# A change to a kernel

A Trainium2 kernel in raw Bass. Each change is traced through the code before it is run; then its result is given, and at the end why.

## The inputs

From the reference program:

~~~python
kernel_name = 'mk_recurrent_d1_jaxref_r2_c3c93b'
_drawn_inputs = setup_inputs
def setup_inputs(seed: int=0):
    np.random.seed(seed)
    _w = jnp.asarray
    def _L0_attn_setup():
        import jax, jax.numpy as jnp
        import numpy as np
        B, S, D, O = (8, 1024, 512, 512)
        key = jax.random.key(seed)
        k_in, k_a, k_bc = jax.random.split(key, 3)
        inputs = jax.random.normal(k_in, (B, S, D), dtype=jnp.float32)
        A = jax.random.uniform(k_a, (D,), minval=-0.99, maxval=0.99, dtype=jnp.float32)
        BC = jax.random.normal(k_bc, (D, O), dtype=jnp.float32) / D
        return {'inputs': inputs, 'A': A, 'BC': BC}
    _L0_attn_in = _L0_attn_setup()
    def _L0_ffn_setup():
        import jax, jax.numpy as jnp
        import numpy as np
        B, S, H, E = (2, 4096, 512, 8)
        SCALE = 0.5
        key = jax.random.key(seed)
        k1, k2 = jax.random.split(key)
        x = jax.random.normal(k1, (B, S, H), dtype=jnp.float32)
        gate_w = jax.random.normal(k2, (E, H), dtype=jnp.float32) * 0.02
        coeff = SCALE * (1.0 + 0.05 * jnp.arange(E, dtype=jnp.float32))
        expert_w = coeff[:, None, None] * jnp.eye(H, dtype=jnp.float32)
        return {'x': x, 'gate_w': gate_w, 'expert_w': expert_w}
    _L0_ffn_in = _L0_ffn_setup()
    _d = {'L0_attn_inputs': _L0_attn_in['inputs'], 'L0_attn_A': _L0_attn_in['A'], 'L0_attn_BC': _L0_attn_in['BC'], 'L0_ffn_gate_w': _L0_ffn_in['gate_w'], 'L0_ffn_expert_w': _L0_ffn_in['expert_w']}
    _x0 = _d['L0_attn_inputs']
    _d['L0_attn_inputs'] = jax.random.normal(jax.random.fold_in(jax.random.key(seed), 1), (4, 2048, 512), dtype=_x0.dtype)
    del _x0
    return _d
def setup_inputs(seed=0):
    import zlib
    import numpy as np
    out = dict(_drawn_inputs(seed))
    spreads = {}
    factors = {}
    for name, (base, spread) in spreads.items():
        noise = np.random.default_rng([zlib.crc32(name.encode()), seed]).standard_normal(out[name].shape)
        drawn = base * np.exp(spread * noise) if base else spread * noise
        out[name] = jnp.asarray(drawn.astype(out[name].dtype))
    for name, factor in factors.items():
        out[name] = (out[name] * factor).astype(out[name].dtype)
    return out
~~~

## The kernel

This version passes the check below. Parts that the changes do not touch are left out, as marked.

~~~python
from contextlib import ExitStack
import numpy as np
import concourse.bass as bass
from concourse import mybir
ALU = mybir.AluOpType
ACT = mybir.ActivationFunctionType
AX = mybir.AxisListType
F32 = mybir.dt.float32
F32R = mybir.dt.float32r
BF16 = mybir.dt.bfloat16
I32 = mybir.dt.int32
P = 128
EPS = 1e-5
def bass_recurrent_routed(nc, x_in, a_in, bc_in, gate_in, expert_in, out):
    BATCH, SEQ, D = x_in.shape
    E = gate_in.shape[0]
    O = bc_in.shape[1]
    TOKENS = BATCH * SEQ
    CH = D // P
    TPG = 2
    GT = TPG * P
    GROUPS = TOKENS // GT
    GPB = SEQ // GT
    BLOCKS = E * CH
    TILES = TOKENS // P + E - 1
    XR = 4
    WR = 2
    RR = 6
    OR = 3
    LOOPS = TILES // RR - 1
    PAD = 16
    ROW = D + O + PAD
    LINE = 16
    COLS = P // CH
    TROWS = E * TOKENS // P + 8
    FILL = 256
    NEW = GT // P
    PLANNED = -(-TILES // 16) * 16
    LATE = 1
    FIRST = 4
    SIDE = 2
    Q = 32
    LAST = (GROUPS - 1) % 2
    EMPTY = TOKENS
    assert D == O and BLOCKS == GROUPS and CH == 4 and WR == 2 and GPB % 4 == 0 and GROUPS % 4 == 0
    rows = nc.dram_tensor("token_rows", (TOKENS, ROW), F32).ap()
    table = nc.dram_tensor("slot_table", (TROWS, P * LINE), I32).ap()
# ... lines 48 to 54 left out
    out_flat = out.rearrange("b s d -> (b s) d")
    w_e = expert_in.rearrange("e (f i r) (j q) -> e f j r i q", i=CH, r=Q, q=P)
    with ExitStack() as ctx:
        def sb(name, shape, dt):
            return ctx.enter_context(nc.sbuf_tensor(name, shape, dt))
        def sem(name):
            return ctx.enter_context(nc.semaphore(name))
# ... lines 62 to 66 left out
        a_col = sb("a_col", [P, CH], F32)
        split = sb("split", [P, 2, 2, CH * GT], F32R)
        xnt = sb("xnt", [P, CH, GT], F32)
        SIZES = {"x": XR * TPG * D, "hs": 2 * CH * GT, "s": 2 * TPG * (O + PAD), "w": WR * D}
        work = sb("work", [P, sum(SIZES.values())], F32)
        at = dict(zip(SIZES, np.cumsum([0, *SIZES.values()]).tolist()))
        def part(start, *shape):
            flat = work[:, start:start + int(np.prod(shape))]
            names = "abcd"[:len(shape)]
            if len(shape) == 1:
                return flat
            return flat.rearrange(f"p ({' '.join(names)}) -> p {' '.join(names)}", **dict(zip(names, shape)))
        x_sb = part(at["x"], XR, TPG, D)
        hs = part(at["hs"], 2, CH, GT)
# ... lines 81 to 88 left out
        o_sb = part(RR * ROW + 2 * D, OR, O)
        plan_at = RR * ROW + 2 * D + OR * O
        slot_tok = part(plan_at, TILES).bitcast(I32)
        assert plan_at >= at["w"] and plan_at + TILES <= sum(SIZES.values())
        blk_i = part(FIRST * ROW, P * LINE).bitcast(I32).rearrange("p (q w) -> p q w", w=LINE)
        assert FIRST * ROW >= 2 * TPG * D
        plan = xnt[:, :, :].rearrange("p c n -> p (c n)")
        sums_at = P + TILES * (E + 1)
        blk_f = plan[:, 0:P]
        past = plan[0:1, P:P + TILES * E].rearrange("p (j e) -> p j e", e=E)
        e_row_f = plan[0:1, P + TILES * E:sums_at]
        def sums(i, n=1):
            return plan[:, sums_at + i * E:sums_at + (i + n) * E]
        tile_i = sums(0, 2).rearrange("p (i e) -> p i e", i=2).bitcast(I32)
# ... lines 103 to 107 left out
        done2_n = sums(6 + FIRST, FIRST).rearrange("p (j e) -> p j e", j=FIRST)
        pick2 = sums(6 + 2 * FIRST, FIRST).rearrange("p (j i) -> p i j", j=FIRST)
        slot2 = sums(6 + 3 * FIRST, 1)[:, 0:FIRST].bitcast(I32)
        ids2_at = sums_at + (7 + 3 * FIRST) * E
        ids2 = plan[:, ids2_at:ids2_at + FIRST * LINE].bitcast(I32).rearrange("p (j w) -> p j w", w=LINE)
        assert ids2_at + FIRST * LINE <= CH * GT and FIRST <= E
        x2_hi = [split[:, v, 0, 0:D] for v in range(2)]
        x2_lo = [split[:, v, 1, 0:D] for v in range(2)]
        ident = sb("ident", [P, P], F32)
        before = sb("before", [P, P], BF16)
# ... lines 118 to 120 left out
        e_row = sb("e_row", [1, TILES], I32)
        score_sb = sb("score_sb", [P, GT], F32)
        score = sb("score", [P, TPG, E], F32)
# ... lines 124 to 135 left out
        top = sb("top", [P, TPG], F32)
        ranked = sb("ranked", [P, TPG, E], F32)
        first = sb("first", [P, TPG], F32)
        onehot = sb("onehot", [P, 2, TPG, E], BF16)
# ... lines 140 to 143 left out
        j_row = sb("j_row", [1, TILES], F32)
        j_first = sb("j_first", [P, FIRST], F32)
        slot_first = sb("slot_first", [P, FIRST], F32)
        pick = sb("pick", [P, 4], F32)
        blk_row = sb("blk_row", [P, 1], I32)
        def bank(name, n=1):
            return ctx.enter_context(nc.psum_tensor(name, [P, n, 512], F32))
        ps_xt = bank("ps_xt", 2)
# ... lines 152 to 155 left out
        USED = (CH - 1) * COLS + E
# ... lines 157 to 161 left out
        bank_score = ps_gate[:, 0, P + USED + E:P + USED + E + TPG * E].rearrange("p (t e) -> p t e", t=TPG)
        part_ps = ps_gate[:, 0, TPG * P:TPG * P + GT]
        slot_ps = ps_gate[:, 0, TPG * P:TPG * P + P]
# ... lines 165 to 183 left out
        blk_loaded = sem("blk_loaded")
# ... lines 185 to 208 left out
        lo_done = sem("lo_done")
# ... lines 210 to 216 left out
        gate_step = sem("gate_step")
# ... lines 218 to 223 left out
        wt_done = sem("wt_done")
# ... lines 225 to 230 left out
        blk_f_ready = sem("blk_f_ready")
        slot_turned = sem("slot_turned")
        slot_tok_ready = sem("slot_tok_ready")
        xn2_ready = sem("xn2_ready")
        x2_done = sem("x2_done")
        x2_hi_done = sem("x2_hi_done")
        x2_lo_done = sem("x2_lo_done")
        z_done = sem("z_done")
        silu_done = sem("silu_done")
        prod_done = sem("prod_done")
        o_ready = sem("o_ready")
        block = ctx.enter_context(nc.Block())
        def rounds(U, it, c, ring):
            return (U // ring) * it + c // ring
        def wait(engine, semaphore, count):
            if not (isinstance(count, int) and count <= 0):
                engine.wait_ge(semaphore, count)
        def block_of(whole, e, c):
            f = c % CH
            return whole[:, bass.ds(CH * (e + c // CH), CH), f * P:(f + 1) * P]
        @block.sync
        def _(sp):
            def load_x(it, c):
                nc.sync.dma_start(x_sb[:, c % XR], x_g[4 * it + c]).then_inc(x_loaded[c % XR], 16)
            def next_x(it, c):
                sp.wait_ge(xt_done, 4 * it + c + 1)
                load_x(it, c + XR)
            def copy_x(it, c):
                nc.sync.dma_start(rows_g[4 * it + c][:, :, 0:D], x_g[4 * it + c]).then_inc(x_copied, 16)
            def store_x(it, c):
                sp.wait_ge(x_loaded[c % XR], 16 * (rounds(4, it, c, XR) + 1))
                nc.sync.dma_start(rows_g[4 * it + c][:, :, 0:D], x_sb[:, c % XR]).then_inc(x_stored[c % XR], 16)
            def store_s(it, c):
                sp.wait_ge(s_taken, TPG * (4 * it + c + 1))
                sp.wait_ge(mv_taken, 4 * it + c + 1)
                nc.sync.dma_start(rows_g[4 * it + c][:, :, D:D + O + PAD], s_out[:, c % 2]).then_inc(s_stored[c % 2], 16)
            def empty(it, c):
                wait(sp, table_empty[c % 2], 16 * rounds(4, it, c, 2))
                nc.sync.dma_start(table_g[4 * it + c], empty_ids[0:NEW * P * LINE // FILL].unsqueeze(1).to_broadcast(
                    [NEW * P * LINE // FILL, E, FILL])).then_inc(table_empty[c % 2], 16)
            def load_w(it, c):
                wait(sp, wt_done, 4 * it + c - WR + 1)
                for j in range(CH):
                    nc.sync.dma_start(w_stage[Q * j:Q * (j + 1), c % WR].rearrange("r (i q) -> r i q", i=CH),
                                      w_e[it + c // CH, c % CH, j]).then_inc(w_loaded[c % WR], 16)
# ... lines 276 to 314 left out
        def _(pool):
# ... lines 316 to 344 left out
            def add_identity(it, c):
                f = Q * (c % CH)
                w = w_stage[:, c % WR, 0:Q]
                diagonal = bass.AP(w.tensor, w.offset, [w.ap[0], (P + Q, CH), (1, Q)])
                pool.wait_ge(w_loaded[c % WR], 16 * CH * (rounds(4, it, c, WR) + 1))
                nc.gpsimd.tensor_tensor(diagonal, diagonal, ident[:, f:f + Q].unsqueeze(1).to_broadcast([P, CH, Q]),
                                        ALU.add).then_inc(w_ready, 1)
            def count(it, c):
                pool.wait_ge(onehot_ready, 4 * it + c + 1)
                wait(pool, rank_done, 4 * it + c)
                wait(pool, seen_ready, 4 * it + c)
                nc.gpsimd.tensor_tensor(seen[:, (c + 1) % 2], seen[:, c % 2], onehot[:, c % 2],
                                        ALU.add).then_inc(seen_ready, 1)
            def low_part(it, c):
                pool.wait_ge(hi_done, 4 * it + c + 1)
                wait(pool, s_done, TPG * (4 * it + c - 1))
                nc.gpsimd.tensor_tensor(hs_lo[c % 2], hs[:, c % 2], hs_hi[c % 2],
                                        ALU.subtract).then_inc(lo_done, 1)
            def ids_of(u):
                return token_id[:, u].rearrange("p t w -> p (t w)")
            def next_ids(it, c):
                v = c % 2
                wait(pool, id_stored[v], 32 * rounds(4, it, c, 2))
                nc.gpsimd.tensor_tensor(ids_of(v), ids_of(v), id_step[:, 0:1].to_broadcast([P, TPG * LINE]),
                                        ALU.add).then_inc(id_ready, 1)
            def scatter_ids(it, c):
                u = c % 4
                pool.wait_ge(table_empty[c % 2], 16 * (rounds(4, it, c, 2) + 1))
                pool.wait_ge(id_ready, 4 * it + c + 1)
                pool.wait_ge(slot_ready, 4 * it + c + 1)
                for t in range(TPG):
                    nc.gpsimd.indirect_dma_start(
                        out=table_flat, out_offset=bass.IndirectOffsetOnAxis(ap=slot_id[:, u, t:t + 1], axis=0),
                        in_=token_id[:, c % 2, t], in_offset=None,
                        bounds_check=E * TOKENS - 1, oob_is_err=False).then_inc(id_stored[c % 2], 16)
            pool.wait_ge(bc_loaded, 16)
            nc.gpsimd.tensor_copy(bc_hi[:, SIDE:], bc_raw[:, SIDE:]).then_inc(bc_last_hi, 1)
            low_part(0, 0)
            pool.wait_ge(bc_lo_done, 2)
            nc.gpsimd.memset(s_out[:, :, :, O + 2:], 0.0).then_inc(pad_ready, 1)
            next_ids(0, 0)
            add_identity(0, 0)
            def group(it, c, left=2):
                count(it, c)
                if left >= 1:
                    low_part(it, c + 1)
                    next_ids(it, c + 1)
                scatter_ids(it, c)
                if left >= 1:
                    add_identity(it, c + 1)
# ... lines 395 to 402 left out
            for v in range(2):
                pool.wait_ge(id_stored[v], 32 * (GROUPS // 2))
            def first_ids(j):
                pool.wait_ge(slot2_ready, 1)
                nc.gpsimd.indirect_dma_start(
                    out=ids2[:, j], out_offset=None, in_=table_flat,
                    in_offset=bass.IndirectOffsetOnAxis(ap=slot2[:, j:j + 1], axis=0),
                    bounds_check=TROWS * P - 1, oob_is_err=False).then_inc(ids2_loaded[j], 16)
            def all_ids():
                pool.wait_ge(blk_row_ready, 1)
                pool.wait_ge(lo_done, GROUPS)
                pool.wait_ge(end_empty, 16)
                nc.gpsimd.indirect_dma_start(
                    out=blk_i[0:PLANNED].rearrange("p q w -> p (q w)"), out_offset=None, in_=table,
                    in_offset=bass.IndirectOffsetOnAxis(ap=blk_row[0:PLANNED, 0:1], axis=0),
                    bounds_check=TROWS - 1, oob_is_err=False).then_inc(blk_loaded, 16)
            def gather(it, c):
                u = c % RR
                n = RR * it + c
                pool.wait_ge(x_copied, 16 * (XR - 1))
                for v in range(XR):
                    pool.wait_ge(x_stored[v], 16 * (GROUPS // XR - (1 if v < XR - 1 else 0)))
                if n < FIRST:
                    pool.wait_ge(ids2_loaded[n], 16)
                    tok = ids2[:, n, 0:1]
                else:
                    pool.wait_ge(slot_tok_ready, 1)
                    wait(pool, o_ready, n - RR + 1)
                    tok = slot_tok[:, n:n + 1]
                nc.gpsimd.indirect_dma_start(
                    out=row_sb[:, u], out_offset=None, in_=rows,
                    in_offset=bass.IndirectOffsetOnAxis(ap=tok, axis=0),
                    bounds_check=TOKENS - 1, oob_is_err=False).then_inc(row_loaded[u], 16)
            def scatter(it, c):
                u = c % OR
                n = RR * it + c
                pool.wait_ge(slot_tok_ready, 1)
                pool.wait_ge(o_ready, n + 1)
                nc.gpsimd.indirect_dma_start(
                    out=out_flat, out_offset=bass.IndirectOffsetOnAxis(ap=slot_tok[:, n:n + 1], axis=0),
                    in_=o_sb[:, u], in_offset=None,
                    bounds_check=TOKENS - 1, oob_is_err=False).then_inc(out_stored[u], 16)
            first_ids(0)
            first_ids(1)
            for v in range(2):
                pool.wait_ge(s_stored[v], 16 * (GROUPS // 2 + (TPG - 1 if v == LAST else 0)))
            gather(0, 0)
            first_ids(2)
            all_ids()
            gather(0, 1)
            gather(0, 2)
            first_ids(3)
            for c in range(3, RR):
                gather(0, c)
            for c in range(TILES):
                scatter(0, c)
                if c + RR < TILES:
                    gather(0, c + RR)
            for u in range(OR):
                pool.wait_ge(out_stored[u], 16 * len(range(u, TILES, OR)))
        @block.scalar
        def _(act):
            def root(it, c):
                act.wait_ge(var_ready, 4 * it + c + 1)
                wait(act, shift_ready, 4 * it + c)
                nc.scalar.activation(std2[:, :], mv[:, c % 4, :, 1], ACT.Sqrt, bias=eps_col[:, 0:1],
                                     scale=4.0).then_inc(std_ready, 1)
            def normalise(it, c, t):
                if t == 0:
                    wait(act, x_stored[c % XR], 16 * (rounds(4, it, c, XR) - (1 if c % XR < XR - 1 else 0) + 1))
                    act.wait_ge(shift_ready, 4 * it + c + 1)
                xt = x_sb[:, c % XR, t]
                nc.scalar.activation(xt, xt, ACT.Identity, bias=shift[:, c % 2, t:t + 1],
                                     scale=mv[:, c % 4, t, 1:2]).then_inc(xn_ready, 1)
            def copy_tail(it, c):
                act.wait_ge(xt_done, 4 * it + c + 1)
                wait(act, part_done, 4 * it + c)
                nc.scalar.copy(xnt[:, CH // 2:], xt_ps[:, CH // 2:]).then_inc(xnt_tail, 1)
            def copy_head(it, c):
                act.wait_ge(scan_done, CH * (4 * it + c) + CH // 2)
                nc.scalar.copy(xnt[:, :CH // 2], xt_ps[:, :CH // 2]).then_inc(xnt_head, 1)
            def copy_parts(it, c):
                act.wait_ge(part_done, 4 * it + c + 1)
                wait(act, score_done, 4 * it + c)
                nc.scalar.copy(score_sb[:, :], part_ps).then_inc(part_copied, 1)
            def high_part(it, c):
                act.wait_ge(scan_done, CH * (4 * it + c + 1))
                wait(act, s_done, TPG * (4 * it + c - 1))
                nc.scalar.copy(hs_hi[c % 2], hs[:, c % 2]).then_inc(hi_done, 1)
            def block_high(it, c):
                act.wait_ge(wt_done, 4 * it + c + 1)
                nc.scalar.copy(block_of(w_hi, it, c), w_turned).then_inc(w_hi_done, 1)
            def take_s(it, c):
                v = c % 2
                wait(act, s_stored[v], 16 * rounds(4, it, c, 2))
                nc.scalar.copy(s_out[:, v, :, O:O + 2], mv[:, c % 4]).then_inc(mv_taken, 1)
                for t in range(TPG):
                    act.wait_ge(s_done, TPG * (4 * it + c) + t + 1)
                    nc.scalar.copy(s_out[:, v, t, 0:O], ps_s[:, 2 * v + t, :]).then_inc(s_taken, 1)
# ... lines 502 to 518 left out
            def group(it, c, left=3, start=False):
                if not start:
                    block_high(0, c - 1)
                if left >= 1:
                    copy_tail(it, c + 1)
                    copy_head(it, c + 1)
                if not start:
                    take_s(it, c - 1)
                if start:
                    copy_parts(0, 1)
                if left >= 1:
                    high_part(it, c + 1)
                if left >= 2:
                    normalise(it, c + 2, 0)
                if left >= 1 and not start:
                    copy_parts(it, c + 1)
                if left >= 2:
                    normalise(it, c + 2, 1)
                if left >= 3:
                    root(it, c + 3)
# ... lines 539 to 545 left out
            def high_x2(it, c):
                act.wait_ge(x2_done, RR * it + c + 1)
                wait(act, z_done, RR * it + c - 1)
                nc.scalar.copy(x2_hi[c % 2], x2_ps[c % 2]).then_inc(x2_hi_done, 1)
            def silu(it, c):
                act.wait_ge(z_done, RR * it + c + 1)
                wait(act, prod_done, RR * it + c - 1)
                nc.scalar.activation(g_ps[c % 2], z_ps[c % 2], ACT.Silu).then_inc(silu_done, 1)
            high_x2(0, 0)
            high_x2(0, 1)
# ... lines 556 to 560 left out
        def _(dve):
            U = GPB
            def statistics(it, c, start=False):
                if start:
                    dve.wait_ge(x_first, 16)
                else:
                    dve.wait_ge(x_loaded[c % XR], 16 * (rounds(U, it, c, XR) + 1))
                for t in range(TPG):
                    if start and t == 1:
                        dve.wait_ge(x_loaded[0], 16)
                    last = nc.vector.bn_stats(stats[:, t, :], x_sb[:, c % XR, t])
                last.then_inc(stats_done, 1)
            def variance(it, c):
                for t in range(TPG):
                    last = nc.vector.bn_aggr(mv[:, c % 4, t], stats[:, t, :])
                last.then_inc(var_ready, 1)
            def scan(it, c):
                n = U * it + c
                v = c % 2
                dve.wait_ge(xt_done, n + 1)
                wait(dve, lo_done, n - 1)
                wait(dve, scan_done, CH * n)
                for k in range(CH):
                    if k == CH // 2:
                        dve.wait_ge(xnt_tail, n + 1)
                    start = 0.0 if c % GPB == 0 else hs[:, 1 - v, k, GT - 1:GT]
                    nc.vector.tensor_tensor_scan(hs[:, v, k, :], a_col[:, k:k + 1].to_broadcast([P, GT]),
                                                 xt_ps[:, k, :], start, ALU.mult, ALU.add).then_inc(scan_done, 1)
            def deviation(it, c, step):
                n = U * it + c
                m = mv[:, c % 4]
                if step == 0:
                    dve.wait_ge(std_ready, n + 1)
                    nc.vector.reciprocal(half[:, :], std2[:, :]).then_inc(dev_step, 1)
                elif step == 1:
                    dve.wait_ge(dev_step, 4 * n + 1)
                    nc.vector.scalar_tensor_tensor(half[:, :], m[:, :, 1], EPS, half[:, :], ALU.add,
                                                   ALU.mult).then_inc(dev_step, 1)
                elif step == 2:
                    dve.wait_ge(dev_step, 4 * n + 2)
                    nc.vector.scalar_tensor_tensor(std[:, :], std2[:, :], 0.25, half[:, :], ALU.mult,
                                                   ALU.add).then_inc(dev_step, 1)
                elif step == 3:
                    dve.wait_ge(dev_step, 4 * n + 3)
                    nc.vector.reciprocal(m[:, :, 1], std[:, :]).then_inc(dev_step, 1)
                else:
                    dve.wait_ge(dev_step, 4 * n + 4)
                    wait(dve, xn_ready, TPG * (n - 1))
                    nc.vector.scalar_tensor_tensor(shift[:, c % 2], m[:, :, 0], -1.0, m[:, :, 1], ALU.mult,
                                                   ALU.mult).then_inc(shift_ready, 1)
            def place(it, c, step):
                n = U * it + c
                u = c % 4
                if step == 0:
                    dve.wait_ge(rank_done, n + 1)
                    nc.vector.tensor_tensor(placed[:, :, :], rank_ps, onehot[:, c % 2], ALU.mult).then_inc(gate_step, 1)
                else:
                    dve.wait_ge(gate_step, 5 * n + 5)
                    wait(dve, id_stored[c % 2], 32 * (rounds(U, it, c, 2) - 1))
                    with nc.allow_low_precision(reason="one whole number below 2**24 and zeros: the sum is exact"):
                        nc.vector.tensor_reduce(slot_id[:, u], placed[:, :, :], AX.X, ALU.add).then_inc(slot_ready, 1)
            def route(it, c, ahead, behind=True):
                n = U * it + c
                v = c % 2
                if ahead:
                    deviation(it, c + 2, 0)
                dve.wait_ge(score_done, n + 1)
                if behind:
                    place(it, c - 1, 0)
                points = bank_score if n < 3 or n == GROUPS - 1 else score
                nc.vector.tensor_reduce(points[:, :, :], score_ps.rearrange("p t k e -> p t e k"), AX.X,
                                        ALU.add).then_inc(gate_step, 1)
                if behind:
                    place(it, c - 1, 1)
                dve.wait_ge(gate_step, 5 * n + 1)
                nc.vector.tensor_reduce(top[:, :], points[:, :, :], AX.X, ALU.max).then_inc(gate_step, 1)
                if ahead:
                    deviation(it, c + 2, 1)
                dve.wait_ge(gate_step, 5 * n + 2)
                for t in range(TPG):
                    last = nc.vector.scalar_tensor_tensor(ranked[:, t], points[:, t], top[:, t:t + 1],
                                                          prio[:, t], ALU.is_equal, ALU.mult)
                last.then_inc(gate_step, 1)
                if ahead:
                    deviation(it, c + 2, 2)
                dve.wait_ge(gate_step, 5 * n + 3)
                nc.vector.tensor_reduce(first[:, :], ranked[:, :, :], AX.X, ALU.max).then_inc(gate_step, 1)
                if ahead:
                    deviation(it, c + 2, 3)
                dve.wait_ge(gate_step, 5 * n + 4)
                wait(dve, rank_done, n - 1)
                wait(dve, seen_ready, n - 1)
                for t in range(TPG):
                    last = nc.vector.tensor_scalar(onehot[:, v, t], ranked[:, t], first[:, t:t + 1], None,
                                                   ALU.is_equal)
                last.then_inc(onehot_ready, 1)
                if ahead:
                    deviation(it, c + 2, 4)
            def turn_w(c):
                dve.wait_ge(w_ready, c + 1)
                wait(dve, w_lo_done, c)
                nc.vector.transpose(w_blocks, w_stage[:, c % WR].rearrange("p (i k r) -> p i k r", i=CH, r=Q)
                                    ).then_inc(wt_done, 1)
            def block_low(it, c):
                n = U * it + c
                dve.wait_ge(w_hi_done, n + 1)
                nc.vector.tensor_tensor(block_of(w_lo, U // CH * it, c), w_turned, block_of(w_hi, U // CH * it, c),
                                        ALU.subtract).then_inc(w_lo_done, 1)
# ... lines 669 to 689 left out
            route(0, 0, False, behind=False)
            def group(it, c, left=3, start=False):
                if left >= 1:
                    scan(it, c + 1)
                if left == 1:
                    place(it, c, 0)
                    place(it, c, 1)
                if left == 0:
                    place(it, c, 0)
                    nc.vector.tensor_scalar(tile_i[:, 0], count_ps, float(P - 1), None, ALU.add).then_inc(plan_step, 1)
                    place(it, c, 1)
                if not start and left >= 1:
                    block_low(0, c - 1)
                if start:
                    for step in range(5):
                        deviation(0, 2, step)
                if left >= 3:
                    statistics(it, c + 3)
                    dve.wait_ge(stats_done, U * it + c + 4)
                    wait(dve, mv_taken, U * it + c)
                    dve.sem_inc(mv_free, 1)
                    variance(it, c + 3)
                if left >= 1:
                    turn_w(c)
                    route(it, c + 1, left >= 3, behind=left > 1)
            for c in range(GROUPS):
                group(0, c, left=GROUPS - 1 - c, start=(c == 0))
            def step(ins, k):
                ins.then_inc(plan_step, 1)
                dve.wait_ge(plan_step, k)
# ... lines 720 to 749 left out
            block_low(0, GROUPS - 1)
            def normalise(it, c):
                row = row_sb[:, c % RR]
                dve.wait_ge(row_loaded[c % RR], 16 * (rounds(RR, it, c, RR) + 1))
                wait(dve, x2_done, RR * it + c - 1)
                nc.vector.tensor_scalar(xn2[:, c % 2].rearrange("p (k j q) -> p j k q", k=CH, q=Q),
                                        row[:, 0:D].rearrange("p (j k q) -> p j k q", k=CH, q=Q),
                                        row[:, D + O:D + O + 1], row[:, D + O + 1:D + O + 2],
                                        ALU.subtract, ALU.mult).then_inc(xn2_ready, 1)
            def low_x2(it, c):
                dve.wait_ge(x2_hi_done, RR * it + c + 1)
                nc.vector.tensor_tensor(x2_lo[c % 2], x2_ps[c % 2], x2_hi[c % 2],
                                        ALU.subtract).then_inc(x2_lo_done, 1)
            def product(it, c):
                dve.wait_ge(silu_done, RR * it + c + 1)
                wait(dve, out_stored[c % OR], 16 * rounds(RR, it, c, OR))
                nc.vector.tensor_tensor(o_sb[:, c % OR], row_sb[:, c % RR, D:D + O], g_ps[c % 2],
                                        ALU.mult).then_inc(prod_done, 1)
            def residual(it, c):
                dve.wait_ge(prod_done, RR * it + c + 1)
                nc.vector.tensor_tensor(o_sb[:, c % OR], o_sb[:, c % OR], row_sb[:, c % RR, 0:D],
                                        ALU.add).then_inc(o_ready, 1)
            def tile(it, c, ahead=3):
                if ahead >= 3:
                    normalise(it, c + 3)
                if ahead >= 2:
                    low_x2(it, c + 2)
                product(it, c)
                residual(it, c)
            normalise(0, 0)
            low_x2(0, 0)
            dve.wait_ge(blk_loaded, 16)
            nc.vector.tensor_copy(blk_f[0:PLANNED], blk_i[0:PLANNED, :, 0]).then_inc(blk_f_ready, 1)
            normalise(0, 1)
            dve.wait_ge(slot_turned, 1)
            nc.vector.tensor_copy(slot_tok[:, :], slot_ps[:, 0:TILES]).then_inc(slot_tok_ready, 1)
            low_x2(0, 1)
            normalise(0, 2)
            for c in range(TILES):
                tile(0, c, ahead=TILES - 1 - c)
        @block.tensor
        def _(pe):
            pe.wait_ge(const_ready, 17)
            def turn_x(it, c):
                wait(pe, scan_done, CH * (4 * it + c))
                wait(pe, xnt_head, 4 * it + c)
                for t in range(TPG):
                    pe.wait_ge(xn_ready, TPG * (4 * it + c) + t + 1)
                    for k in range(CH):
                        last = nc.tensor.transpose(xt_ps[:, k, t * P:(t + 1) * P],
                                                   x_sb[:, c % XR, t, k * P:(k + 1) * P], ident[:, :])
                last.then_inc(xt_done, 1)
            def score_parts(it, c, placed=False):
                pe.wait_ge(xnt_tail, 4 * it + c + 1)
                pe.wait_ge(xnt_head, 4 * it + c + 1)
                wait(pe, slot_ready, 4 * it + c - (0 if placed else 1))
                wait(pe, onehot_ready, 4 * it + c)
                for k in range(CH):
                    last = nc.tensor.matmul(part_ps[k * COLS:(k + 1) * COLS], gate_col[:, k], xnt[:, k],
                                            start=True, stop=True)
                last.then_inc(part_done, 1)
            def scores(it, c):
                pe.wait_ge(part_copied, 4 * it + c + 1)
                for t in range(TPG):
                    last = nc.tensor.transpose(turned_ps[:, t, 0:USED], score_sb[0:USED, t * P:(t + 1) * P],
                                               ident[0:USED, 0:USED])
                last.then_inc(score_done, 1)
            def ranks(it, c, counted=False):
                pe.wait_ge(onehot_ready, 4 * it + c + 1)
                wait(pe, seen_ready, 4 * it + c)
                wait(pe, slot_ready, 4 * it + c)
                nc.tensor.matmul(rank_ps, ones[:, :], e_base[:, :, :], start=True, stop=False)
                for i in range(TPG):
# ... lines 823 to 835 left out
            def product_hi(it, c, t, first=False):
                v = c % 2
                if t == 0:
                    pe.wait_ge(hi_done, 4 * it + c + 1)
                    wait(pe, s_taken, TPG * (4 * it + c - 1))
                for k in range(CH):
                    if first and t == 0 and k % SIDE == 0:
                        pe.wait_ge(bc_lo_done, k // SIDE + 1)
                    left = hs_hi[v][:, k, t * P:(t + 1) * P]
                    nc.tensor.matmul(ps_s[:, 2 * v + t], left, bc_hi[:, k], start=(k == 0), stop=False)
                    nc.tensor.matmul(ps_s[:, 2 * v + t], left, bc_lo[:, k], start=False, stop=False)
            def product_lo(it, c, t):
                v = c % 2
                pe.wait_ge(lo_done, 4 * it + c + 1)
                for k in range(CH):
                    last = nc.tensor.matmul(ps_s[:, 2 * v + t], hs_lo[v][:, k, t * P:(t + 1) * P], bc_hi[:, k],
                                            start=False, stop=(k == CH - 1))
                last.then_inc(s_done, 1)
            def keep_warm(idle_bank, times):
                for _ in range(times):
                    nc.tensor.transpose(idle_bank[:, 0:P], ident[:, :], ident[:, :])
# ... lines 857 to 867 left out
            def group(it, c, first=False):
                if first:
                    product_hi(it, c, 0, first=(c == 0))
                    turn_x(it, c + 1)
                    product_hi(it, c, 1)
                    product_lo(it, c, 0)
                    score_parts(it, c + 1)
                else:
                    turn_x(it, c + 1)
                    product_hi(it, c, 0)
                    product_hi(it, c, 1)
                    score_parts(it, c + 1)
                    product_lo(it, c, 0)
                product_lo(it, c, 1)
                scores(it, c + 1)
                ranks(it, c)
# ... lines 884 to 902 left out
            product_lo(0, GROUPS - 1, 1)
            def stay_busy(times):
                for _ in range(times):
                    nc.tensor.matmul(x2_ps[1], w_hi[:, 0, 0:P], w_hi[:, 0], start=True, stop=True)
            stay_busy(18)
            pe.wait_ge(ids2_loaded[0], 16)
            stay_busy(17)
            def turn_x2(it, c):
                v = c % 2
                pe.wait_ge(xn2_ready, RR * it + c + 1)
                wait(pe, x2_lo_done, RR * it + c - 1)
                for k in range(CH):
                    last = nc.tensor.transpose(x2_ps[v][:, k * P:(k + 1) * P], xn2[:, v, k * P:(k + 1) * P],
                                               ident[:, :])
                last.then_inc(x2_done, 1)
            def turn_slots():
                pe.wait_ge(blk_f_ready, 1)
                nc.tensor.transpose(slot_ps[:, 0:PLANNED], blk_f[0:PLANNED],
                                    ident[0:PLANNED, 0:PLANNED]).then_inc(slot_turned, 1)
            def expert(it, c, e):
                v = c % 2
                pe.wait_ge(x2_lo_done, RR * it + c + 1)
                wait(pe, silu_done, RR * it + c - 1)
                for k in range(CH):
                    hi, lo = x2_hi[v][:, k * P:(k + 1) * P], x2_lo[v][:, k * P:(k + 1) * P]
                    wh, wl = w_hi[:, e * CH + k], w_lo[:, e * CH + k]
                    nc.tensor.matmul(z_ps[v], hi, wh, start=(k == 0), stop=False)
                    nc.tensor.matmul(z_ps[v], hi, wl, start=False, stop=False)
                    last = nc.tensor.matmul(z_ps[v], lo, wh, start=False, stop=(k == CH - 1))
                    if isinstance(it, int) and it + c == 0 and k == CH - 2:
                        turn_slots()
                last.then_inc(z_done, 1)
            def tile(it, c, ahead=True):
                e = nc.tensor.value_load(e_row[0:1, bass.ds(RR * it + c, 1)], min_val=0, max_val=E - 1)
                if ahead:
                    turn_x2(it, c + 1)
                expert(it, c, e)
            pe.wait_ge(e_row_ready, 1)
            pe.wait_ge(w_lo_done, BLOCKS)
            turn_x2(0, 0)
            stay_busy(6)
            tile(0, 0, ahead=False)
            turn_x2(0, 1)
            for c in range(1, RR):
                tile(0, c)
            with pe.Fori(1, LOOPS) as it:
                for c in range(RR):
                    tile(it, c)
            for c in range(RR * LOOPS, TILES):
                tile(0, c, ahead=c + 1 < TILES)
_INS = ["L0_attn_inputs", "L0_attn_A", "L0_attn_BC", "L0_ffn_gate_w", "L0_ffn_expert_w"]
def kernel(**inputs):
    import numpy as _np
    import concourse.bacc as _bacc
    from concourse import mybir as _mybir
    from concourse.bass_utils import run_bass_kernel_spmd as _run
    nc = _bacc.Bacc("TRN2", target_bir_lowering=False, num_devices=1)
    arrays, args = {}, []
    for name in _INS:
        a = _np.ascontiguousarray(inputs[name])
        arrays[f"in_{name}_dram"] = a
        args.append(nc.dram_tensor(f"in_{name}_dram", a.shape, _mybir.dt.from_np(a.dtype), kind="ExternalInput").ap())
    shape = inputs["L0_attn_inputs"].shape
    out = nc.dram_tensor("out_0_dram", shape, _mybir.dt.float32, kind="ExternalOutput").ap()
    bass_recurrent_routed(nc, *args, out)
    r = _run(nc, [arrays], core_ids=[0])
    return r.results[0]["out_0_dram"]
~~~

## The check

Each version is built for the chip and then run in the instruction-level simulator with its race detector on. The run must end, and the outputs must be finite and agree with the reference within bounds. A version can fail by a data race, a semaphore race, a deadlock, NaN or inf, wrong values, a read of memory that it has not written, or a refusal by the build. The simulator fills memory that was never written with NaN and refuses most reads of bytes that still belong to an earlier tile. The race detector takes semaphore waits and drains, with what follows from them, as order. Queue order serves between TensorE's matmuls and transposes, except in the row-tile case below; on another engine it does not order a compute instruction's write after an earlier compute instruction's read, whatever the distance. It also counts as data races, when nothing orders them, two engines on one PSUM bank and 32-partition quadrant, reads included; two matmuls from different row tiles of one tiling mode into one bank and quadrant; and two Pool instructions in which different Q7 cores both read or both write the same 16 partitions, the cores being counted from each operand's start partition. A wait on an engine's compute instruction covers its earlier compute instructions. Most reads of SBUF or PSUM bytes last written under another tensor's name are refused, padding included.

## Change 1, to the kernel above

~~~diff
--- before.py
+++ after.py
@@ -37,7 +37,7 @@
     NEW = GT // P
     PLANNED = -(-TILES // 16) * 16
     LATE = 1
-    FIRST = 4
+    FIRST = 6
     SIDE = 2
     Q = 32
     LAST = (GROUPS - 1) % 2
@@ -67,7 +67,7 @@
         a_col = sb("a_col", [P, CH], F32)
         split = sb("split", [P, 2, 2, CH * GT], F32R)
         xnt = sb("xnt", [P, CH, GT], F32)
-        SIZES = {"x": XR * TPG * D, "hs": 2 * CH * GT, "s": 2 * TPG * (O + PAD), "w": WR * D}
+        SIZES = {"x": XR * TPG * D, "hs": 2 * CH * GT, "s": 2 * TPG * (O + PAD), "w": WR * D, "end": 32}
         work = sb("work", [P, sum(SIZES.values())], F32)
         at = dict(zip(SIZES, np.cumsum([0, *SIZES.values()]).tolist()))
         def part(start, *shape):
@@ -90,8 +90,8 @@
         plan_at = RR * ROW + 2 * D + OR * O
         slot_tok = part(plan_at, TILES).bitcast(I32)
         assert plan_at >= at["w"] and plan_at + TILES <= sum(SIZES.values())
-        blk_i = part(FIRST * ROW, P * LINE).bitcast(I32).rearrange("p (q w) -> p q w", w=LINE)
-        assert FIRST * ROW >= 2 * TPG * D
+        blk_i = part(RR * ROW + 2 * D, P * LINE).bitcast(I32).rearrange("p (q w) -> p q w", w=LINE)
+        assert FIRST == RR and RR * ROW + 2 * D >= at["s"]
         plan = xnt[:, :, :].rearrange("p c n -> p (c n)")
         sums_at = P + TILES * (E + 1)
         blk_f = plan[:, 0:P]
@@ -108,9 +108,8 @@
         done2_n = sums(6 + FIRST, FIRST).rearrange("p (j e) -> p j e", j=FIRST)
         pick2 = sums(6 + 2 * FIRST, FIRST).rearrange("p (j i) -> p i j", j=FIRST)
         slot2 = sums(6 + 3 * FIRST, 1)[:, 0:FIRST].bitcast(I32)
-        ids2_at = sums_at + (7 + 3 * FIRST) * E
-        ids2 = plan[:, ids2_at:ids2_at + FIRST * LINE].bitcast(I32).rearrange("p (j w) -> p j w", w=LINE)
-        assert ids2_at + FIRST * LINE <= CH * GT and FIRST <= E
+        assert sums_at + (7 + 3 * FIRST) * E <= CH * GT and FIRST <= E
+        ids2 = sb("ids2", [P, FIRST, LINE], I32)
         x2_hi = [split[:, v, 0, 0:D] for v in range(2)]
         x2_lo = [split[:, v, 1, 0:D] for v in range(2)]
         ident = sb("ident", [P, P], F32)
@@ -410,7 +409,7 @@
                     bounds_check=TROWS * P - 1, oob_is_err=False).then_inc(ids2_loaded[j], 16)
             def all_ids():
                 pool.wait_ge(blk_row_ready, 1)
-                pool.wait_ge(lo_done, GROUPS)
+                pool.wait_ge(wt_done, BLOCKS)
                 pool.wait_ge(end_empty, 16)
                 nc.gpsimd.indirect_dma_start(
                     out=blk_i[0:PLANNED].rearrange("p q w -> p (q w)"), out_offset=None, in_=table,
@@ -436,23 +435,25 @@
             def scatter(it, c):
                 u = c % OR
                 n = RR * it + c
-                pool.wait_ge(slot_tok_ready, 1)
+                if n >= FIRST:
+                    pool.wait_ge(slot_tok_ready, 1)
+                tok = ids2[:, n, 0:1] if n < FIRST else slot_tok[:, n:n + 1]
                 pool.wait_ge(o_ready, n + 1)
                 nc.gpsimd.indirect_dma_start(
-                    out=out_flat, out_offset=bass.IndirectOffsetOnAxis(ap=slot_tok[:, n:n + 1], axis=0),
+                    out=out_flat, out_offset=bass.IndirectOffsetOnAxis(ap=tok, axis=0),
                     in_=o_sb[:, u], in_offset=None,
                     bounds_check=TOKENS - 1, oob_is_err=False).then_inc(out_stored[u], 16)
             first_ids(0)
             first_ids(1)
             for v in range(2):
                 pool.wait_ge(s_stored[v], 16 * (GROUPS // 2 + (TPG - 1 if v == LAST else 0)))
-            gather(0, 0)
-            first_ids(2)
+            for c in range(FIRST - 2):
+                gather(0, c)
+                if c < FIRST - 3:
+                    first_ids(c + 2)
             all_ids()
-            gather(0, 1)
-            gather(0, 2)
-            first_ids(3)
-            for c in range(3, RR):
+            first_ids(FIRST - 1)
+            for c in range(FIRST - 2, FIRST):
                 gather(0, c)
             for c in range(TILES):
                 scatter(0, c)
@@ -522,11 +523,13 @@
                 if left >= 1:
                     copy_tail(it, c + 1)
                     copy_head(it, c + 1)
+                if left == 1:
+                    high_part(0, c + 1)
                 if not start:
                     take_s(it, c - 1)
                 if start:
                     copy_parts(0, 1)
-                if left >= 1:
+                if left >= 2:
                     high_part(it, c + 1)
                 if left >= 2:
                     normalise(it, c + 2, 0)
@@ -574,7 +577,7 @@
                 for t in range(TPG):
                     last = nc.vector.bn_aggr(mv[:, c % 4, t], stats[:, t, :])
                 last.then_inc(var_ready, 1)
-            def scan(it, c):
+            def scan(it, c, between=False):
                 n = U * it + c
                 v = c % 2
                 dve.wait_ge(xt_done, n + 1)
@@ -582,6 +585,9 @@
                 wait(dve, scan_done, CH * n)
                 for k in range(CH):
                     if k == CH // 2:
+                        if between:
+                            place(it, c - 1, 0)
+                            place(it, c - 1, 1)
                         dve.wait_ge(xnt_tail, n + 1)
                     start = 0.0 if c % GPB == 0 else hs[:, 1 - v, k, GT - 1:GT]
                     nc.vector.tensor_tensor_scan(hs[:, v, k, :], a_col[:, k:k + 1].to_broadcast([P, GT]),
@@ -627,7 +633,7 @@
                 dve.wait_ge(score_done, n + 1)
                 if behind:
                     place(it, c - 1, 0)
-                points = bank_score if n < 3 or n == GROUPS - 1 else score
+                points, order = (bank_score, bank_score) if n < 3 or n == GROUPS - 1 else (score, ranked)
                 nc.vector.tensor_reduce(points[:, :, :], score_ps.rearrange("p t k e -> p t e k"), AX.X,
                                         ALU.add).then_inc(gate_step, 1)
                 if behind:
@@ -638,20 +644,20 @@
                     deviation(it, c + 2, 1)
                 dve.wait_ge(gate_step, 5 * n + 2)
                 for t in range(TPG):
-                    last = nc.vector.scalar_tensor_tensor(ranked[:, t], points[:, t], top[:, t:t + 1],
+                    last = nc.vector.scalar_tensor_tensor(order[:, t], points[:, t], top[:, t:t + 1],
                                                           prio[:, t], ALU.is_equal, ALU.mult)
                 last.then_inc(gate_step, 1)
                 if ahead:
                     deviation(it, c + 2, 2)
                 dve.wait_ge(gate_step, 5 * n + 3)
-                nc.vector.tensor_reduce(first[:, :], ranked[:, :, :], AX.X, ALU.max).then_inc(gate_step, 1)
+                nc.vector.tensor_reduce(first[:, :], order[:, :, :], AX.X, ALU.max).then_inc(gate_step, 1)
                 if ahead:
                     deviation(it, c + 2, 3)
                 dve.wait_ge(gate_step, 5 * n + 4)
                 wait(dve, rank_done, n - 1)
                 wait(dve, seen_ready, n - 1)
                 for t in range(TPG):
-                    last = nc.vector.tensor_scalar(onehot[:, v, t], ranked[:, t], first[:, t:t + 1], None,
+                    last = nc.vector.tensor_scalar(onehot[:, v, t], order[:, t], first[:, t:t + 1], None,
                                                    ALU.is_equal)
                 last.then_inc(onehot_ready, 1)
                 if ahead:
@@ -690,10 +696,7 @@
             route(0, 0, False, behind=False)
             def group(it, c, left=3, start=False):
                 if left >= 1:
-                    scan(it, c + 1)
-                if left == 1:
-                    place(it, c, 0)
-                    place(it, c, 1)
+                    scan(it, c + 1, between=left == 1)
                 if left == 0:
                     place(it, c, 0)
                     nc.vector.tensor_scalar(tile_i[:, 0], count_ps, float(P - 1), None, ALU.add).then_inc(plan_step, 1)
@@ -777,16 +780,18 @@
                 product(it, c)
                 residual(it, c)
             normalise(0, 0)
+            normalise(0, 1)
             low_x2(0, 0)
-            dve.wait_ge(blk_loaded, 16)
-            nc.vector.tensor_copy(blk_f[0:PLANNED], blk_i[0:PLANNED, :, 0]).then_inc(blk_f_ready, 1)
-            normalise(0, 1)
-            dve.wait_ge(slot_turned, 1)
-            nc.vector.tensor_copy(slot_tok[:, :], slot_ps[:, 0:TILES]).then_inc(slot_tok_ready, 1)
+            normalise(0, 2)
             low_x2(0, 1)
-            normalise(0, 2)
             for c in range(TILES):
+                if c == 2:
+                    dve.wait_ge(blk_loaded, 16)
+                    nc.vector.tensor_copy(blk_f[0:PLANNED], blk_i[0:PLANNED, :, 0]).then_inc(blk_f_ready, 1)
                 tile(0, c, ahead=TILES - 1 - c)
+                if c == 2:
+                    dve.wait_ge(slot_turned, 1)
+                    nc.vector.tensor_copy(slot_tok[:, :], slot_ps[:, 0:TILES]).then_inc(slot_tok_ready, 1)
         @block.tensor
         def _(pe):
             pe.wait_ge(const_ready, 17)
@@ -929,8 +934,6 @@
                     nc.tensor.matmul(z_ps[v], hi, wh, start=(k == 0), stop=False)
                     nc.tensor.matmul(z_ps[v], hi, wl, start=False, stop=False)
                     last = nc.tensor.matmul(z_ps[v], lo, wh, start=False, stop=(k == CH - 1))
-                    if isinstance(it, int) and it + c == 0 and k == CH - 2:
-                        turn_slots()
                 last.then_inc(z_done, 1)
             def tile(it, c, ahead=True):
                 e = nc.tensor.value_load(e_row[0:1, bass.ds(RR * it + c, 1)], min_val=0, max_val=E - 1)
@@ -940,11 +943,11 @@
             pe.wait_ge(e_row_ready, 1)
             pe.wait_ge(w_lo_done, BLOCKS)
             turn_x2(0, 0)
-            stay_busy(6)
-            tile(0, 0, ahead=False)
-            turn_x2(0, 1)
-            for c in range(1, RR):
+            stay_busy(4)
+            for c in range(RR):
                 tile(0, c)
+                if c == 2:
+                    turn_slots()
             with pe.Fori(1, LOOPS) as it:
                 for c in range(RR):
                     tile(it, c)
~~~

### Trace

1. Hunks in order.
 - FIRST goes from 4 to 6.
 - SIZES gains "end": 32, so the SBUF tensor work grows.
 - blk_i moves to `part(RR * ROW + 2 * D, P * LINE)`, with a new assert.
 - ids2 becomes its own SBUF tensor [P, 6, 16] I32.
 - all_ids waits on wt_done instead of lo_done.
 - scatter takes ids2 for n < 6. The Pool start order of first_ids, gather and all_ids changes.
 - ACT: high_part(31) moves ahead of take_s(30) when left == 1.
 - DVE: place(30) moves into the middle of scan(31). route gets `order`, which is bank_score in PSUM for n < 3 and n == 31.
 - DVE tail: the blk_i to blk_f copy moves before tile 2, and the slot_tok copy after tile 2.
 - PE: turn_slots moves out of expert(0) to after tile(0, 2). stay_busy goes from 6 to 4, and the loop is plain.

2. Constants. TOKENS = 8192, GROUPS = BLOCKS = 32, TILES = 64 + 7 = 71, RR = 6, ROW = 1040, PLANNED = 80. In floats per partition, x is 0..4096, hs 4096..6144, s 6144..8256, w 8256..9280 and end 9280..9312.
 row_sb slots fill 0..6240 by the arithmetic of RR * ROW. o_sb starts at 6240 + 1024 = 7264 and holds 3 × 512, ending at 8800. slot_tok is 8800..8871. blk_i is 7264..9312, which ends exactly at the new end. The assert 7264 >= 6144 and FIRST == RR both hold.

3. plan layout. sums_at = 128 + 71 × 9 = 767. The end of the sums is 767 + 25 × 8 = 967 <= 1024, and 6 <= 8. slot2 takes 6 of 8 columns. ids2 is written only by first_ids and read only after `ids2_loaded[n]`. The SBUF growth is about 512 bytes. This part closes.

4. Does all_ids overwrite live data of the first phase? Its range covers part of s_out and all of w_stage. The Pool queue has already waited for both s_stored counts, so s_out has been read out. `pool.wait_ge(wt_done, BLOCKS)` covers the turns of w_stage. The hs region lies below 7264, so the lost lo_done wait is not needed for blk_i. Gathers 3 to 5 reach 3120..6240, over hs and the first of s. The stores of s need s_done of every group, and s_done needs lo_done, so these closed too.

5. Does anything of the second phase share blk_i's bytes? `o_sb = part(RR * ROW + 2 * D, OR, O)` is printed, unchanged, and starts at the same 7264. So o_sb slot 0 is blk_i columns q = 0..31, slot 1 is q = 32..63 and slot 2 is q = 64..95, on partitions 0..79.
 The reader of blk_i is the DVE copy `nc.vector.tensor_copy(blk_f[0:PLANNED], blk_i[0:PLANNED, :, 0])`, which now runs under `if c == 2`. The loop by hand:
 - c = 0: tile(0, 0) does normalise(3) and low_x2(2). Then product(0, 0) writes o_sb[:, 0], which is 7264..7776, and residual(0, 0) rewrites it.
 - c = 1: product and residual write o_sb[:, 1], which is 7776..8288.
 - c = 2: only here comes `dve.wait_ge(blk_loaded, 16)`, followed by the copy.

6. Could another wait order the all_ids DMA before product(0, 0)? product waits on silu_done >= 1 and on `out_stored` with count 16 × 0, which is dropped. silu_done comes from z_done, x2_lo_done, xn2_ready and row_loaded[0]. normalise(3) on the same DVE queue adds row_loaded[3].
 On Pool the issue order is gather 0, first_ids 2, gather 1, first_ids 3, gather 2, first_ids 4, gather 3, all_ids, first_ids 5, gathers 4 and 5. Gather 3 is issued before all_ids, so row_loaded[3] says nothing of it. Normalise(4), in tile 1, waits for gather 4. That gather is later than all_ids, but tile 1 comes after product(0, 0). The Trainium skill's page on DMA names the completion semaphore as the order, and blk_loaded is waited for nowhere before c == 2.
 So the DMA write of blk_i and the DVE writes of o_sb[:, 0] meet unordered on partitions 0..79.

7. The values fail on either timing. If the DMA lands first, products 0 and 1 overwrite the ids of positions q = 0..63 in each planned row before the copy, and slot_tok gets activations in place of tokens. If the DMA lands after product 0, the output rows of tile 0 or the products are replaced by ids. In the version before the change, blk_i sat at FIRST * ROW = 4160..6208, apart from o_sb.

8. Second-phase waits. Gather 6 waits for slot_tok_ready, set after DVE tile 2. Tile 2 needs rows up to normalise(5), and gather 5 is issued earlier. PE turn_slots follows tile(0, 2) and needs blk_f_ready, set after DVE tile 1. DVE slot_turned comes after residual(2), which needs z 2 from tile(0, 2). No cycle appears. The slot_tok write over blk_i's bytes is ordered through slot_turned and blk_f_ready.

9. route in PSUM. order = bank_score is fp32. scalar_tensor_tensor then has one PSUM tensor input, prio as the other and top as scalar. The PSUM page allows one PSUM input and 4-byte writes, so this is legal if prio is in SBUF, which the left-out lines would show. Can PE write the bank meanwhile? For n = 1 and 2, place(n-1, 0) waits for rank_done n first, and score_parts(n+1) waits for onehot_ready n+1, so PE stays away. This closes for those trips.

10. place(30) inside scan(31). It waits for rank_done >= 31. ACT copy_parts(31) now and before follows high_part(31), which needs scan_done 128, hence place(30). If ranks(30) were issued after scores(31), a cycle would close: scores needs part_copied(31). The PE tail (the lines before `product_lo(0, GROUPS - 1, 1)`) is left out. The parameters `placed` and `counted` point to ranks(30) being issued ahead, which would have no cycle. This stays a small risk of a hang.

11. Weighing. The overlap of blk_i with o_sb rests entirely on printed lines and holds on every schedule: there is a DMA write against DVE writes with no wait between. Wrong values would follow from the same overlap, but they show only at the end, after the race. The possible cycle of step 10 would come earlier yet rests on unseen lines. The forecast is a data race on the work tensor at 7264..7776, between all_ids and product of tile 0.

Verdict before the run: it fails with a data race (chance of passing: 3 in 100).

### Result

The version failed with a data race.

~~~text
RaceCondition: Single-core race (core 0)
WRITE(work) without proper synchronization with prior op WRITE(work) that updates blk_loaded to 16, but this WRITE only waited on blk_loaded >= 0. The prior op is SDMA packets on SWDGE queue 0 (qPoolDynamic) engines 0,1,2,3,4,5,6,7,8,9,10,11,12,13,14,15 (#73 on engine 0).
Prior Instruction I-1070 :  PL DMACopy out=[dt.int32@work_set+7264:[[9312, 80], [1, 2048]]] in=[dt.int32@slot_table_set:[[2048, 520], [1, 2048]], dt.int32@blk_row_set:[[1, 80], [1, 1]], R[Pool_val_519_1068]] queue=qPoolDynamic mode=Copy oob_is_err=False cce_op=AluOpType.bypass single_packet=False ant_dge_precooked=False  update:S[blk_loaded]+=16
Current Instruction I-5019 : DVE TensorTensor wait:S[silu_done]>=1 out=[dt.float32@work_set+7264:[[9312, 128], [1, 512]]] in=[dt.float32@work_set+512:[[9312, 128], [1, 512]], dt.float32@ps_s_set+1024:[[2048, 128], [1, 512]]] op=AluOpType.mult  update:S[prod_done]++1
~~~

## Trying a fix

Steps 5 and 6 found this: I-1070 is the all_ids DMA into work+7264, and I-5019 is product(0, 0), waiting only for silu_done. Moving the copy under c == 2 exposed the shared bytes. The repair must finish that copy before product reuses them, without taking further SBUF.

~~~diff
--- before.py
+++ after.py
@@ -786,7 +786,8 @@
             low_x2(0, 1)
             for c in range(TILES):
-                if c == 2:
+                if c == 0:
                     dve.wait_ge(blk_loaded, 16)
                     nc.vector.tensor_copy(blk_f[0:PLANNED], blk_i[0:PLANNED, :, 0]).then_inc(blk_f_ready, 1)
+                    dve.wait_ge(blk_f_ready, 1)
                 tile(0, c, ahead=TILES - 1 - c)
                 if c == 2:
~~~

The wait for blk_loaded now orders the DMA before every write of o_sb, and the wait for blk_f_ready orders the copy's read before product(0, 0). Pool issues all_ids before any scatter, so no cycle arises there. Early scatters still use ids2, and slot_tok stays after tile 2. No space is added. The unseen order of ranks(30) and scores(31), named in step 10, remains the main risk. Chance of passing: 77 in 100.

The patched version passed the check.

The run passed, so the repaired order holds in the simulator and no second fault shows; it was not run on a chip. The patch cures the fault: the DMA and the copy both end before `product(0, 0)`, while the shared bytes stay shared. It gives up part of the change, since the first product, `normalise(3)` and `low_x2(2)` again stand behind the table load. Late `slot_tok` and the scatters through `ids2` remain.

## Why change 1 failed

The rule that decides the case is in the Trainium skill's page on DMA: of the counts of a DMA's completion semaphore, only the full one shows that it has landed. Before the change, `blk_i` lay at 4160 to 6208, away from `o_sb`, and the copy and its wait stood before the first product. Gathers 4 and 5, which reuse those bytes, waited for `slot_tok_ready`.

A chip would be harmed too (not run): if the DMA lands first, products 0 and 1 overwrite ids before the copy at `c == 2`.

The trace in hindsight. Steps 5 and 6 decided it. The sizes, offsets and wait counts recount correctly.

Step 1 names the wrong trip of `take_s`. The ACT group that calls `high_part(0, c + 1)` for group 31 has c = 30, and it calls `take_s(it, c - 1)`, so `high_part(31)` moves ahead of `take_s(29)`, not of `take_s(30)`. The verdict does not rest on this.

Step 7 holds. `scatter(0, 1)` stands behind gather 6 on the Pool queue, and that gather waits for `slot_tok_ready`, which follows the copy at `c == 2`. So the DMA cannot land after scatter 1 has read `o_sb[:, 1]`: landing earlier than product 1 it loses ids, and landing later it spoils that slot.

Step 10 left a possible hang open, resting on left-out PE tail lines and a guess from parameter names. The failing run already settled it: DVE reached the product of tile 0, which its queue holds after `scan(31)` with `place(30)` inside. The patched version, which keeps that order, ran to its end. Step 9 left open where `prio` lies; the same runs show that the build accepts the operands.

To carry over. When a change moves a buffer inside a shared hand-laid tensor or delays its reader, compute the float ranges of every other view of that tensor. Check that each write that could run after the load's issue either misses the range or is ordered after the buffer's read, which must itself be ordered after the load's full completion count.
